# A change to a kernel

A Trainium2 kernel in Tile. Each change is traced through the code before it is run; then its result is given, and at the end why.

## The inputs

From the reference program:

~~~python
kernel_name = 'mk_recurrent_d2_jaxref_r4_4890a3'
~~~

The reference program's inputs, by name, type and shape:

~~~text
L0_attn_x: float32 [4, 1024, 512]
L0_attn_Wqkv: float32 [512, 1536]
L0_attn_bqkv: float32 [1536]
L0_attn_Wout: float32 [512, 512]
L0_attn_bout: float32 [512]
L0_attn_slopes: float32 [16]
L0_ffn_w_fc: float32 [2048, 512]
L0_ffn_w_proj: float32 [512, 2048]
L1_attn_wq: float32 [512, 512]
L1_attn_wk: float32 [512, 512]
L1_attn_wv: float32 [512, 512]
L1_attn_wo: float32 [512, 512]
L1_ffn_wq_gate: int32 [1408, 512]
L1_ffn_s_gate: float32 [1408]
L1_ffn_wq_up: int32 [1408, 512]
L1_ffn_s_up: float32 [1408]
L1_ffn_wq_down: int32 [512, 1408]
L1_ffn_s_down: float32 [512]
~~~

## The kernel

This version passes the check below. Parts that the changes do not touch are left out, as marked.

~~~python
import math
from collections import deque
from contextlib import ExitStack
import numpy as np
import concourse.bass as bass
import concourse.tile as tile
from concourse import mybir
from concourse.masks import make_identity
from concourse._compat import with_exitstack
F32 = mybir.dt.float32
F32R = mybir.dt.float32r
I32 = mybir.dt.int32
AF = mybir.ActivationFunctionType
ALU = mybir.AluOpType
AX = mybir.AxisListType
P = 128
B, N, D = 4, 1024, 512
NT = B * N
H, HD = 16, 32
KD = D // P
NTILE = NT // P
BLK = 512
TPB = BLK // P
NBLK = NT // BLK
# ... lines 25 to 27 left out
QEPS = 1e-6
@with_exitstack
def kernel_body(ctx, tc, ins, out):
    nc = tc.nc
    PSUM = bass.MemoryType.PSUM
    const = ctx.enter_context(tc.tile_pool(name="const", bufs=1))
    dram = ctx.enter_context(tc.tile_pool(name="dram", bufs=1, space=bass.MemoryType.DRAM))
# ... lines 35 to 37 left out
    def big(name):
        return psum.tile([P, 2, 512], F32, tag="big", name=name)
    def acc(name):
        return psum.tile([P, 512], F32, tag="acc", name=name)
    def tr(name):
        return psum.tile([P, 4, P], F32, tag="tr", name=name)
    x1 = dram.tile([NT, D], F32, tag="x1", name="x1")
    x1_t = x1.rearrange("(t p) d -> t p d", p=P)
    s0 = dram.tile([NT, D], F32, tag="s0", name="s0")
    s0_t = s0.rearrange("(t p) d -> t p d", p=P)
    ident = const.tile([P, P], F32, tag="ident", name="ident")
    make_identity(nc, ident)
    ones = const.tile([P, P], F32, tag="ones", name="ones")
    nc.vector.memset(ones, 1.0)
    eps5 = const.tile([P, 1], F32, tag="eps5", name="eps5")
    nc.vector.memset(eps5, 1e-5)
    eps6 = const.tile([P, 1], F32, tag="eps6", name="eps6")
    nc.vector.memset(eps6, 1e-6)
    less128 = const.tile([P, 1], F32, tag="less128", name="less128")
    nc.vector.memset(less128, -128.0)
    onesr = const.tile([P, P], F32R, tag="onesr", name="onesr")
    nc.vector.tensor_copy(onesr, ones)
    xpool = ctx.enter_context(tc.tile_pool(name="xn", bufs=2, reuse_waits="tile"))
    def xpair(name):
        return [xpool.tile([P, KD, BLK], F32, tag=f"xp{n}", name=f"{name}_{n}") for n in range(2)]
    es1 = ExitStack()
    w0 = es1.enter_context(tc.tile_pool(name="w0", bufs=1, reuse_waits="tile"))
    shared = ("wk", "wq", "wv", "wo")
    def shared_tile(tag, name):
        return w0.tile([P, KD, D], F32, tag=tag, name=name)
    layer0 = ctx.enter_context(ExitStack())
    st0 = [const.tile([P, TPB, 4], F32, tag=f"st0_{i}", name=f"st0_{i}") for i in range(NBLK)]
    st1 = const.tile([P, NTILE, 2], F32, tag="st1", name="st1")
    shift = const.tile([P, NTILE], F32, tag="shift", name="shift")
    one_i = const.tile([P, TPB], I32, tag="one_i", name="one_i")
    nc.vector.memset(one_i, 1)
    xnT_d = [dram.tile([KD, P, N], F32, tag=f"xnT{b}", name=f"xnT_d{b}") for b in range(B)]
    xp0_d = [
        [dram.tile([KD, P, BLK], F32, tag=f"xp0_{i}_{m}", name=f"xp0_d{i}_{m}") for m in range(2)]
        for i in range(NBLK)
    ]
    more_d = dram.tile([NBLK, BLK], F32, tag="more", name="more_d")
    def moments(pool, src, dst, name, pinned=False):
        n = src.shape[1] // 512
        bs = pool.tile([P, n, 6], F32, tag=f"bs{n}", name=f"bs_{name}")
        for c in range(n):
            seen = nc.vector.bn_stats(bs[:, c, :], src[:, c * 512 : (c + 1) * 512])
            if pinned:
                tc.keep_in_program_order(seen)
        nc.vector.bn_aggr(dst, bs.rearrange("p c s -> p (c s)"))
    def inv_std(v, eps):
        nc.scalar.activation(v, v, AF.Sqrt, bias=eps)
        nc.vector.reciprocal(v, v)
    def root(v, eps, pool, name, pinned=False):
        n = v.shape[1]
        w = pool.tile([P, 3, n], F32, tag="rw", name=f"rw_{name}")
        bits = pool.tile([P, n], I32, tag="rb", name=f"rb_{name}")
# ... lines 95 to 107 left out
    def norm1(blk, pool):
        ts = slice(blk * TPB, (blk + 1) * TPB)
        root(st1[:, ts, 1], 1e-5, pool, f"n{blk}", True)
        nc.vector.scalar_tensor_tensor(
            shift[:, ts], st1[:, ts, 0], -1.0, st1[:, ts, 1], ALU.mult, ALU.mult
        )
    def transpose_to(dst, src, name, on_scalar):
        t = tr(f"tr_{name}")
        for k in range(4):
            nc.tensor.transpose(t[:, k, :], src[:, k * P : (k + 1) * P], ident)
        if on_scalar:
            nc.scalar.copy(dst, t)
        else:
            nc.vector.tensor_copy(dst, t)
    NH0 = FF0 // P
    f0w = layer0.enter_context(tc.tile_pool(name="f0w", bufs=1, reuse_waits="tile"))
    f0s = layer0.enter_context(tc.tile_pool(name="f0s", bufs=2, reuse_waits="tile"))
# ... lines 125 to 129 left out
    wpj = [f0w.tile([P, D], F32R, tag=f"wpj{c}", name=f"wpj{c}") for c in range(wpj0)]
# ... lines 131 to 137 left out
    gam = {n: f0w.tile([P, 4], F32, tag=f"gam_{n}", name=f"gam_{n}") for n in chunks}
    part0 = {n: f0w.tile([P, NH0], F32, tag=f"part_{n}", name=f"part_{n}") for n in chunks}
    def raw0(n, c, use):
        w = f0s.tile([P, D], F32, tag="raw", name=f"raw_{n}{c}_{use}")
        tc.keep_in_program_order(nc.sync.dma_start(out=w, in_=chunks[n][c]))
        return w
    def magnitude(n, c, w):
        tc.keep_in_program_order(
            nc.vector.tensor_reduce(
                part0[n][:, c : c + 1], w, AX.X, ALU.add, apply_absolute_value=True
            )
        )
    def thresholds(n):
        tot = tr(f"tot_{n}")[:, 0, :]
        nc.tensor.matmul(tot[:, :NH0], lhsT=ones, rhs=part0[n], start=True, stop=True)
        g = gam[n]
        nc.vector.tensor_reduce(g[:, 0:1], tot[:, :NH0], AX.X, ALU.add)
        nc.vector.tensor_scalar(g[:, 0:1], g[:, 0:1], 1.0 / (FF0 * D), None, ALU.mult)
        nc.vector.tensor_scalar(g[:, 1:2], g[:, 0:1], QEPS, 0.5, ALU.add, ALU.mult)
        nc.vector.tensor_scalar(g[:, 2:3], g[:, 1:2], -1.0, None, ALU.mult)
        nc.vector.tensor_scalar(g[:, 3:4], g[:, 0:1], 0.5, None, ALU.mult)
    def ternary(n, c, w):
        if n == "fc":
            k, j = divmod(c, FF0 // D)
            dst = wfc[k][:, j * D : (j + 1) * D]
        else:
            dst = wpj[c]
        neg = f0s.tile([P, D], F32, tag="neg", name=f"neg_{n}{c}", bufs=1)
        tc.keep_in_program_order(
            nc.vector.tensor_scalar(neg, w, gam[n][:, 2:3], None, ALU.is_lt)
        )
        nc.vector.scalar_tensor_tensor(dst, w, gam[n][:, 1:2], neg, ALU.is_gt, ALU.subtract)
    def weights0():
        jobs = [(magnitude, n, c) for n in chunks for c in range(NH0)]
        jobs += [(ternary, "fc", c) for c in range(NH0)] + [(ternary, "pj", c) for c in range(wpj0)]
        w = raw0(*jobs[0][1:], 0)
        for m, (job, n, c) in enumerate(jobs):
            nxt = raw0(*jobs[m + 1][1:], m + 1) if m + 1 < len(jobs) else None
            if m == 2 * NH0:
                for each in chunks:
                    thresholds(each)
            job(n, c, w)
            w = nxt
            yield
    xparts = {}
    def ffn_in(blk):
        xparts[blk] = xpair(f"xp_{blk}")
        for m in range(2):
            tc.keep_in_program_order(
                nc.sync.dma_start(out=xparts[blk][m], in_=xp0_d[blk][m].rearrange("k p n -> p k n"))
            )
    with ExitStack() as es:
        psum = es.enter_context(
            tc.tile_pool(name="psum0", bufs=2, space=PSUM, reuse_waits="tile")
        )
        wp = es.enter_context(tc.tile_pool(name="a0w", bufs=1, reuse_waits="tile"))
        p2 = es.enter_context(tc.tile_pool(name="a0", bufs=2, reuse_waits="tile"))
        xt = {}
        def load_x(blk):
            for i in range(TPB):
                t = blk * TPB + i
                xt[t] = p2.tile([P, D], F32, tag="x", name=f"x0_{t}", bufs=4)
                nc.sync.dma_start(out=xt[t], in_=x_t[t])
# ... lines 201 to 204 left out
        held = [w.rearrange("p k n -> p (k n)") for j in range(2) for w in xpair(f"wqkv{j}")]
        wqkv = [w[:, : 3 * D] for w in held]
        bqk = wp.tile([P, 8], F32, tag="bqk", name="bqk")
# ... lines 208 to 215 left out
        slb = wp.tile([P, H], F32, tag="slb", name="slb")
        nc.sync.dma_start(out=slb, in_=ins["slopes"].partition_broadcast(P))
        slp = wp.tile([P, 4], F32, tag="slp", name="slp")
        nc.sync.dma_start(out=slp, in_=ins["slopes_p"])
        bdmask = wp.tile([P, P], F32, tag="bdmask", name="bdmask")
        nc.sync.dma_start(out=bdmask, in_=ins["c_bdmask"])
        kj = wp.tile([P, 1], F32, tag="kj", name="kj")
# ... lines 223 to 225 left out
        wout = wp.tile([P, KD, D], F32, tag="wout", name="wout")
        nc.sync.dma_start(out=wout, in_=ins["Wout"].rearrange("(k p) n -> p k n", p=P))
        dec = wp.tile([P, H, P], F32, tag="dec", name="dec")
        qdec = held[0][:, 3 * D :].rearrange("p (g i) -> p g i", i=P)
        kdec = wp.tile([P, H], F32, tag="kdec", name="kdec")
        blkdec = wp.tile([P, 4], F32, tag="blkdec", name="blkdec")
        state = [wp.tile([P, TPB + 1, P], F32, tag=f"st{g}", name=f"state{g}") for g in range(4)]
        xnTs, vs, oTs = {}, {}, {}
        mores = {}
        def moments0(blk):
            st = st0[blk]
            for i in range(TPB):
                t = blk * TPB + i
                moments(p2, xt[t], st[:, i, 0:2], f"a{t}", True)
            nc.vector.tensor_copy(st[:, :, 2], st[:, :, 1])
            inv_std(st[:, :, 1], eps5)
            xnTs[blk] = p2.tile([P, KD, BLK], F32, tag="xnT", name=f"xnT0_{blk}")
            norms0(blk)
        def norms0(blk):
            st = st0[blk]
            nc.vector.tensor_tensor(st[:, :, 3], st[:, :, 1], st[:, :, 1], ALU.mult)
            nc.vector.tensor_tensor(st[:, :, 3], st[:, :, 3], st[:, :, 2], ALU.mult)
            inv_std(st[:, :, 3], eps6)
            nc.gpsimd.dma_start(out=more_d[blk].rearrange("(i p) -> p i", p=P), in_=st[:, :, 3])
        def scale(blk):
            more = mores[blk] = p2.tile([P, BLK], F32, tag="s", name=f"more_{blk}")
            tc.keep_in_program_order(
                nc.sync.dma_start(out=more, in_=more_d[blk].partition_broadcast(P))
            )
            for k in range(KD):
                x = xnTs[blk][:, k, :]
                tc.keep_in_program_order(nc.gpsimd.tensor_tensor(x, x, more, ALU.mult))
        def split(blk, k):
            x = xnTs[blk][:, k, :]
            hi = p2.tile([P, BLK], F32, tag="xn", name=f"hi_{blk}_{k}")
            tc.keep_in_program_order(nc.scalar.copy(hi.bitcast(F32R), x))
            tc.keep_in_program_order(
                nc.vector.tensor_tensor(x.bitcast(F32R), x, hi, ALU.subtract)
            )
            for m, part in enumerate((hi, x)):
                tc.keep_in_program_order(nc.gpsimd.dma_start(out=xp0_d[blk][m][k], in_=part))
        def turn0(blk, i):
            st = st0[blk]
            t = blk * TPB + i
            xn = p2.tile([P, D], F32, tag="xn", name=f"xn0_{t}")
            nc.vector.tensor_scalar(
                xn, xt.pop(t), st[:, i, 0:1], st[:, i, 1:2], ALU.subtract, ALU.mult
            )
            transpose_to(xnTs[blk][:, :, i * P : (i + 1) * P], xn, f"x0_{t}", True)
        def values(blk, i):
            if i == 0:
                vs[blk] = p2.tile([P, TPB, D], F32, tag="v", name=f"v0_{blk}")
            a = acc(f"v0ps_{blk}_{i}")
            for k in range(KD):
                nc.tensor.matmul(
                    a, lhsT=xnTs[blk][:, k, i * P : (i + 1) * P], rhs=wqkv[k][:, 2 * D : 3 * D],
                    start=(k == 0), stop=(k == KD - 1),
                )
            nc.vector.tensor_tensor(vs[blk][:, i, :], a, vb, ALU.add)
        def output(blk, i):
            a = acc(f"wo0_{blk}_{i}")
            for g in range(4):
                nc.tensor.matmul(
                    a, lhsT=oTs[blk, g][:, i * P : (i + 1) * P], rhs=wout[:, g, :],
                    start=(g == 0), stop=(g == 3),
                )
            s = p2.tile([P, D], F32, tag="s", name=f"s0_{blk}_{i}")
            nc.vector.tensor_tensor(s, a, boutb, ALU.add)
            nc.sync.dma_start(out=s0_t[blk * TPB + i], in_=s)
        def project(blk, g):
            nm = f"{blk}_{g}"
            qT = p2.tile([P, BLK], F32, tag="qT", name=f"qT0_{nm}")
            kT = p2.tile([P, BLK], F32, tag="kT", name=f"kT0_{nm}")
# ... lines 299 to 308 left out
            qd = p2.tile([P, TPB, P], F32, tag="qd", name=f"qd0_{nm}")
# ... lines 310 to 314 left out
        def used(blk):
            return TPB if blk % 2 == 0 else TPB - 1
        def turn_k(blk, g, kT):
# ... lines 318 to 322 left out
            kd = p2.tile([P, TPB, P], F32, tag="kd", name=f"kd0_{nm}", bufs=1)
# ... lines 324 to 353 left out
        def scores(blk, g, qT, kT):
# ... lines 355 to 365 left out
            for pair in range(2):
                pt = p2.tile([P, 2, TPB, P], F32, tag="pt", name=f"pt0_{nm}_{pair}", bufs=3)
# ... lines 368 to 375 left out
        def outs(blk, g, qd, pts):
# ... lines 377 to 394 left out
            oTs[blk, g] = p2.tile([P, BLK], F32, tag="oT", name=f"oT0_{nm}", bufs=6)
# ... lines 396 to 398 left out
        xnTs[0] = p2.tile([P, KD, BLK], F32, tag="xnT", name="xnT0_0")
        for i in range(TPB + 1):
            if i < TPB:
                bs = p2.tile([P, 1, 6], F32, tag="bs1", name=f"bs_a{i}")
# ... lines 403 to 414 left out
        with tc.tile_pool(name="decw", bufs=1) as dp:
            cst = dp.tile([P, 3, P], F32, tag="cst", name="cst")
# ... lines 417 to 472 left out
    with ExitStack() as es:
        pp = es.enter_context(
            tc.tile_pool(name="psumf0", bufs=1, space=PSUM, reuse_waits="tile")
        )
        p2 = es.enter_context(tc.tile_pool(name="f0", bufs=2, reuse_waits="tile"))
        def tr0(name):
            return pp.tile([P, KD, P], F32, tag="tr", name=name)
        hparts, sums, mvs, x1s, xnTp = {}, {}, {}, {}, {}
        for c in range(wpj0, NH0):
            wpj.append(p2.tile([P, D], F32R, tag=f"wpj{c}", name=f"wpj{c}", bufs=1))
        rows = p2.tile([P, D], F32, tag="rows", name="rows", bufs=1)
        before = None
        def hidden(blk, c):
            nonlocal before
            xp = xparts[blk]
            a = pp.tile([P, BLK], F32, tag="fc", name=f"fc_{blk}_{c}", bufs=2)
# ... lines 489 to 494 left out
            h = p2.tile([P, BLK], F32, tag="h", name=f"h_{blk}_{c}", bufs=3)
            nc.scalar.activation(h, a, AF.Gelu, scale=gam["fc"][:, 0:1])
            hp = [
                p2.tile([P, BLK], F32R, tag=f"hp{n}", name=f"hp{n}_{blk}_{c}", bufs=10)
# ... lines 499 to 501 left out
            sq = p2.tile([P, BLK], F32, tag="sq", name=f"sq_{blk}_{c}")
            nc.scalar.activation(sq, h, AF.Square)
            nc.vector.tensor_tensor(hp[1], h, hp[0].bitcast(F32), ALU.subtract)
            if c == 0:
                sums[blk] = p2.tile([P, 2, BLK], F32, tag="sums", name=f"sums_{blk}")
            sm = sums[blk]
            if c == 1:
                nc.gpsimd.tensor_tensor(sm[:, 0, :], before[0], h, ALU.add)
                nc.vector.tensor_tensor(sm[:, 1, :], before[1], sq, ALU.add)
            elif c:
                nc.gpsimd.tensor_tensor(sm[:, 0, :], sm[:, 0, :], h, ALU.add)
                nc.vector.tensor_tensor(sm[:, 1, :], sm[:, 1, :], sq, ALU.add)
            before = h, sq
            hparts[blk, c] = hp
        def stats(blk):
            sm = sums.pop(blk)
            ms = tr0(f"ms_{blk}")[:, 0, : 2 * TPB].rearrange("p (n i) -> p n i", n=2)
            for i in range(TPB):
# ... lines 520 to 524 left out
            mv = mvs[blk] = p2.tile([P, 4, TPB], F32, tag="mv", name=f"mv_{blk}")
# ... lines 526 to 534 left out
        def proj(blk, i, c):
            t = blk * TPB + i
            if c == 0:
                ds[i] = pp.tile([P, D], F32, tag="pj", name=f"pj_{t}", bufs=5)
            for n in range(2):
                nc.tensor.matmul(
                    ds[i], lhsT=hparts[blk, c][n][:, i * P : (i + 1) * P], rhs=wpj[c],
                    start=(c == 0 and n == 0), stop=(c == NH0 - 1 and n == 1),
                )
        def gate(blk, i):
            t = blk * TPB + i
            mv = mvs[blk]
            last = blk == NBLK - 1 and i >= 2
            x = p2.tile([P, D], F32, tag="xl" if last else "xr", name=f"x0r_{t}")
            nc.sync.dma_start(out=x, in_=x_t[t])
            s = p2.tile([P, D], F32, tag="sl" if last else "s", name=f"s0_{t}")
            nc.sync.dma_start(out=s, in_=s0_t[t])
            sc = mv[:, 3, i : i + 1]
            y = p2.tile([P, D], F32, tag="y", name=f"y0_{t}")
            nc.vector.scalar_tensor_tensor(y, rows, mv[:, 0, i : i + 1], ds.pop(i), ALU.mult, ALU.add)
            th = x1s[t] = p2.tile([P, D], F32, tag="th", name=f"th0_{t}", bufs=5)
            nc.scalar.activation(th, y, AF.Tanh, scale=sc)
            nc.vector.scalar_tensor_tensor(th, th, 1.0, y, ALU.add, ALU.mult)
            nc.vector.scalar_tensor_tensor(th, th, sc, s, ALU.mult, ALU.mult)
            add, queue = (nc.vector, nc.gpsimd) if blk == NBLK - 1 else (nc.gpsimd, nc.sync)
            add.tensor_tensor(th, th, x, ALU.add)
            queue.dma_start(out=x1_t[t], in_=th)
            if blk < NBLK - 1:
                moments(p2, th, st1[:, t, :], f"c{t}")
            elif i == TPB - 1:
                for m in range(t - TPB + 1, t + 1):
                    moments(p2, x1s[m], st1[:, m, :], f"c{m}", True)
        def turn_out(blk, i):
            t = blk * TPB + i
            if i == 0:
                xnTp[blk] = p2.tile([P, KD, BLK], F32, tag="xnTp", name=f"xnTp_{blk}", bufs=1)
            xn = p2.tile([P, D], F32, tag="xn", name=f"xn1_{t}")
            nc.scalar.activation(
                xn, x1s.pop(t), AF.Identity, bias=shift[:, t : t + 1], scale=st1[:, t, 1:2]
            )
            tp = tr0(f"tr_x1_{t}")
# ... lines 576 to 578 left out
            if i == TPB - 1:
                b, h = divmod(blk, 2)
                nc.sync.dma_start(
                    out=xnT_d[b].rearrange("k p n -> p k n")[:, :, h * BLK : (h + 1) * BLK],
                    in_=xnTp.pop(blk),
                )
        es.enter_context(tc.manual_schedule(engines={mybir.EngineType.PE}))
        W = {}
        for g in range(NH0 * NBLK + 2 + 2 * TPB):
            blk, c = divmod(g, NH0)
            if g == NH0 * NBLK:
                for n in ("wk", "wq", "wv"):
                    W[n] = shared_tile(n, n)
                    tc.keep_in_program_order(
                        nc.gpsimd.dma_start(
                            out=W[n], in_=ins[n + "T"].rearrange("(k p) n -> p k n", p=P)
                        )
                    )
            if blk < NBLK:
                if c == 1 and blk + 1 < NBLK:
                    ffn_in(blk + 1)
                hidden(blk, c)
                if blk == 0 and wpj0 + c < NH0:
                    ternary("pj", wpj0 + c, raw0("pj", wpj0 + c, "f"))
            for i in range(TPB):
                q = g - 2 - 2 * i
                if 0 <= q < NH0 * NBLK:
                    proj(q // NH0, i, q % NH0)
            if c == 0 and blk == 1:
                rps = tr0("rows_ps").rearrange("p k c -> p (k c)")
                for w in range(NH0):
# ... lines 610 to 612 left out
                nc.scalar.copy(rows, rps)
            if blk and c == 1:
                stats(blk - 1)
            if blk and c % 2 and c < 2 * TPB:
                gate(blk - 1, c // 2)
            if blk and c == 12:
                norm1(blk - 1, p2)
            if 0 < blk < NBLK and c >= 14:
                turn_out(blk - 1, c - 14)
            if blk >= 2 and c in (0, 2):
                turn_out(blk - 2, 2 + c // 2)
    layer0.close()
    s1 = dram.tile([NT, D], F32, tag="s1", name="s1")
    s1_t = s1.rearrange("(t p) d -> t p d", p=P)
    sg, su, sg2, sgu = [
        const.tile([P, NH1], F32, tag=n, name=n) for n in ("sg", "su", "sg2", "sgu")
# ... lines 629 to 633 left out
    w1 = es1.enter_context(tc.tile_pool(name="a1w", bufs=1, reuse_waits="tile"))
    needed = []
# ... lines 636 to 641 left out
    def weight(stage, pool, pinned=False):
# ... lines 643 to 645 left out
        if n == "down":
            src = ins["wq_downT"][c * P : (c + 1) * P, :].rearrange("p (k n) -> p k n", n=P)
        else:
            src = ins[f"wq_{n}T"][:, c * P : (c + 1) * P].rearrange("(k p) n -> p k n", p=P)
        load = nc.sync.dma_start(out=q, in_=src)
        j = m // 4
        if j not in fours:
            tag = quads[j] if j < len(quads) else f"wf{j}"
            fours[j] = pool.tile([P, KD, D], F32, tag=tag, name=f"wf{j}")
        w = ws[n, c] = fours[j][:, m % 4, :].bitcast(F32R).rearrange("p (k n) -> p k n", n=P)
        if pinned:
            tc.keep_in_program_order(load)
        def less():
            if pinned:
                tc.keep_in_program_order(
                    nc.scalar.activation(w, q, AF.Identity, bias=less128)
                )
            else:
                nc.vector.tensor_scalar(w, q, -128.0, None, ALU.add)
        return less
    def parts1(blk, stage, pinned=False):
        b, h = divmod(blk, 2)
        xp = [a.bitcast(F32R) for a in xpair(f"xp1_{blk}")]
        for k in range(KD):
# ... lines 670 to 681 left out
    with ExitStack() as es:
        wp = es.enter_context(tc.tile_pool(name="a1c", bufs=1, reuse_waits="tile"))
        p2 = es.enter_context(tc.tile_pool(name="a1", bufs=2, reuse_waits="tile"))
        def ring(name):
            return pp.tile([P, 2, 512], F32, tag="ring", name=name, bufs=3)
        def acc1(name):
            return pp.tile([P, 512], F32, tag="acc1", name=name)
        TB = N // P
        QKS = 1.0 / math.sqrt(HD)
        xnTs, heads = {}, {}
        def load1(b):
            xnTs[b] = xpair(f"xnT1_{b}")
            for h in range(2):
                load = nc.sync.dma_start(
                    out=xnTs[b][h],
                    in_=xnT_d[b].rearrange("k p n -> p k n")[:, :, h * BLK : (h + 1) * BLK],
                )
                if b:
                    tc.keep_in_program_order(load)
        load1(0)
        cs = w1.tile([P, 2, N], F32, tag="cs", name="cs")
        nc.sync.dma_start(out=cs, in_=ins["c_rope"])
        twice = []
        turned_d = [
            dram.tile([8, 512], F32, tag=f"turned{i}", name=f"turned_d{i}") for i in range(2)
        ]
        partner = []
        for i in range(2):
            m2 = wp.tile([P, TPB, HD], F32, tag=f"m2_{i}", name=f"m2_{i}")
            nc.gpsimd.memset(m2, 0.0)
            twice.append(m2)
            rr = wp.tile([P, 512], F32, tag=f"rr_{i}", name=f"rr_{i}")
            nc.gpsimd.memset(rr, 0.0)
            partner.append(rr)
        def cols4(out, lhsT, rhs, start, stop):
            for r0 in range(0, P, HD):
                nc.tensor.matmul(
                    out[r0 : r0 + HD, :], lhsT=lhsT[:, r0 : r0 + HD], rhs=rhs,
                    start=start, stop=stop,
                )
        def late(i):
            t = NTILE - TPB + i
            x = p2.tile([P, D], F32, tag="x", name=f"x1_{t}", bufs=1)
            tc.keep_in_program_order(nc.sync.dma_start(out=x, in_=x1_t[t]))
            xn = p2.tile([P, D], F32, tag="xn", name=f"xn1_{t}", bufs=1)
            tc.keep_in_program_order(
                nc.scalar.activation(
                    xn, x, AF.Identity, bias=shift[:, t : t + 1], scale=st1[:, t, 1:2]
                )
            )
            return xn
        def late_turn(i, xn):
            cols = slice((TB - TPB + i) * P, (TB - TPB + i + 1) * P)
            tp = acc1(f"tr_x1_l{i}").rearrange("p (k c) -> p k c", c=P)
            for k in range(KD):
                nc.tensor.transpose(tp[:, k, :], xn[:, k * P : (k + 1) * P], ident)
            xt = p2.tile([P, KD, P], F32, tag="xt", name=f"xt_l{i}", bufs=1)
            nc.scalar.copy(xt, tp)
            nc.sync.dma_start(out=xnT_d[B - 1].rearrange("k p n -> p k n")[:, :, cols], in_=xt)
        def heads_in(b, g, bank, queues={}):
            nm = f"{b}_{g}"
            v = p2.tile([P, TB, P], F32, tag="v", name=f"v1_{nm}", bufs=3)
            kT = p2.tile([P, N], F32, tag="wkT", name=f"wkT1_{nm}", bufs=3)
            qT = p2.tile([P, N], F32, tag="wqT", name=f"wqT1_{nm}", bufs=3)
            heads[b, g] = v, kT, qT
            def turned(n, dst, half):
                xnT = xnTs[b][half]
                a = bank(f"{n}1_{nm}_{half}")
                for k in range(KD):
                    for j in range(2):
                        part = slice(j * 256, (j + 1) * 256)
                        cols4(
                            a[:, part], W[n][:, k, g * P : (g + 1) * P], xnT[:, k, part], k == 0 and j == 0, k == KD - 1 and j == 1,
                        )
                        if k < KD - 1 or j == 0:
                            yield
                cols = slice(half * 512, (half + 1) * 512)
                raw = p2.tile([P, 512], F32, tag="raw", name=f"raw_{n}_{nm}_{half}", bufs=3)
                nc.scalar.copy(raw, a)
                rr = partner[half]
                for r0 in range(0, P, HD):
                    swaps = (r0, r0 + HD // 4), (r0 + HD // 4, r0)
                    for queue, (d0, s0) in zip(queues.get((n, half), (nc.sync, nc.sync)), swaps):
                        queue.dma_start(
                            out=rr[d0 : d0 + HD // 4, :], in_=raw[s0 : s0 + HD // 4, :]
                        )
                nc.vector.tensor_tensor(dst[:, cols], a, cs[:, 0, cols], ALU.mult)
                nc.gpsimd.tensor_tensor(rr, rr, cs[:, 1, cols], ALU.mult)
                nc.gpsimd.tensor_tensor(dst[:, cols], dst[:, cols], rr, ALU.add)
                yield
            def straight(half):
                xnT = xnTs[b][half]
                a = bank(f"v1ps_{nm}_{half}")
                for i in range(TPB):
                    for k in range(KD):
# ... lines 777 to 779 left out
                        )
                        if k % 2 and (k < KD - 1 or i < TPB - 1):
                            yield
                nc.scalar.copy(
# ... lines 784 to 788 left out
            ]
        def total(z, part, kb, n):
            for h in range(4):
                nc.tensor.matmul(
                    z[h * HD : (h + 1) * HD, :], lhsT=ones[:, :HD], rhs=part[:, h, :],
                    start=(kb == 0), stop=(kb == n - 1),
                )
        def divide(u, yr, z):
            b, g, qh = u
            zs = p2.tile([P, 512], F32, tag="zs", name=f"zs_{b}_{g}_{qh}", bufs=1)
            nc.scalar.copy(zs, z)
            yT = p2.tile([P, 512], F32, tag=f"yT{qh}", name=f"yT_{b}_{g}_{qh}", bufs=5 + qh)
            for c in range(TPB):
                cols = slice(c * P, (c + 1) * P)
                nc.vector.reciprocal(zs[:, cols], zs[:, cols])
            nc.gpsimd.tensor_tensor(yT, yr, zs, ALU.mult)
            yTs[b][g, qh] = yT
        def wo_out(b, qh, yT, bank):
            def chain(i):
                a = bank(f"wo1_{b}_{i}")
                c0 = (i % TPB) * P
                for g in range(4):
                    for j in range(2):
                        cols = slice(j * 256, (j + 1) * 256)
                        cols4(
                            a[:, cols], yT[g, qh][:, c0 : c0 + P], W["wo"][:, g, cols],
                            g == 0 and j == 0, g == 3 and j == 1,
                        )
                        if g < 3 or j == 0:
                            yield
                so = p2.tile([P, D], F32, tag="so", name=f"so_{b}_{i}")
                nc.scalar.copy(so, a)
                nc.sync.dma_start(out=s1_t[b * TB + i], in_=so)
                yield
            return [chain(i) for i in range(qh * TPB, (qh + 1) * TPB)]
        spots = 0
        def spread(name):
            nonlocal spots
            spots += 1
            return ring(name)[:, 0, :] if spots % 2 else acc1(name)
        def advance(parts):
            nonlocal chain
            for _ in range(parts):
                if chain is not None:
                    next(chain)
        def top(u, j, pair, mx):
            b, g, qh = units[u]
            _, kT, qT = heads[b, g]
            qt, n = j // 2, j % 2
            sq = ring(f"sq_{u}_{j}_{pair}")
            q0 = qh * 512 + qt * P
            for hh in range(2):
                r = slice((2 * pair + hh) * HD, (2 * pair + hh + 1) * HD)
                nc.tensor.matmul(
                    sq[:, hh, :], lhsT=qT[r, q0 : q0 + P],
                    rhs=kT[r, n * 512 : (n + 1) * 512], start=True, stop=True,
                )
            nc.vector.tensor_reduce(mx[:, qt, 2 * pair : 2 * pair + 2, n], sq, AX.X, ALU.max)
        def turn_max(u):
            mt = p2.tile([P, TPB, HD], F32, tag="mt", name=f"mt_{u}")
            nc.vector.transpose(
                mt.rearrange("p q c -> p (q c)"), twice[u % 2].rearrange("p q c -> p (q c)")
            )
            at = turned_d[u % 2]
            to = at.rearrange("c (q i b) -> i c q b", q=TPB, i=4)
            for i in range(4):
                nc.sync.dma_start(out=to[i], in_=mt[i * HD : i * HD + 8])
            mTs[u] = p2.tile([P, 512], F32, tag="mT", name=f"mT_{u}")
            for h in range(4):
                nc.sync.dma_start(
                    out=mTs[u][h * HD : h * HD + 2, :], in_=at[2 * h : 2 * h + 2, :]
                )
        def expo(u, kb, pT):
            b, g, qh = units[u]
            _, kT, qT = heads[b, g]
            sks = [ring(f"sk_{u}_{kb}_{pair}") for pair in range(2)]
            for h in range(4):
                r = slice(h * HD, (h + 1) * HD)
                nc.tensor.matmul(
                    sks[h // 2][:, h % 2, :], lhsT=kT[r, kb * P : (kb + 1) * P],
                    rhs=qT[r, qh * 512 : (qh + 1) * 512], start=True, stop=False,
                )
            for h in range(4):
                r = slice(h * HD, h * HD + 2)
                nc.tensor.matmul(
                    sks[h // 2][:, h % 2, :], lhsT=onesr[r, :], rhs=mTs[u][r, :].bitcast(F32R),
# ... lines 875 to 880 left out
        def weigh(u, kb, pT, y):
            v = heads[units[u][0], units[u][1]][0]
            for h in range(4):
                r = slice(h * HD, (h + 1) * HD)
                nc.tensor.matmul(
                    y[r, :], lhsT=v[:, kb, r], rhs=pT[:, h, :],
                    start=(kb == 0), stop=(kb == TB - 1),
                )
        loaded = None
        def exps(e):
            if not 0 <= e < TB * nu:
                return
            u, kb = divmod(e, TB)
            pT = pTs[e] = p2.tile([P, 4, 512], F32, tag="pT", name=f"pT_{e}", bufs=3)
            expo(u, kb, pT)
            if u == nu - 2:
                return
            k0 = TB // 2 if u == nu - 1 else 0
            add = nc.vector if e + LAG >= TB * nu else nc.gpsimd
            if kb == k0 + 1:
                parts[u] = p2.tile([P, 4, 512], F32, tag="part", name=f"part_{u}")
                add.tensor_tensor(parts[u], pTs[e - 1], pT, ALU.add)
            elif kb > k0:
                add.tensor_tensor(parts[u], parts[u], pT, ALU.add)
        def raw1(name):
            return p2.tile([P, 512], F32, tag="raw", name=name, bufs=3)
        es.enter_context(tc.manual_schedule(engines={mybir.EngineType.PE}))
        units = [(b, g, qh) for b in range(B) for g in range(4) for qh in range(2)]
        nu, LAG = len(units), TB + 4
        yTs = {b: {} for b in range(B)}
        chain = None
        with tc.tile_pool(name="psumst", bufs=1, space=PSUM, reuse_waits="tile") as ps:
            banks = [ps.tile([P, 512], F32, tag=f"b{i}", name=f"first_{i}") for i in range(8)]
            firsts = [banks[i] for i in (0, 1, 5, 7, 4, 3)]
            queues = {
                ("wk", 0): (nc.sync, nc.scalar),
                ("wk", 1): (nc.sync, nc.gpsimd),
                ("wq", 0): (nc.sync, nc.scalar),
                ("wq", 1): (nc.sync, nc.gpsimd),
            }
            for m, c in enumerate(heads_in(0, 0, lambda name: firsts.pop(0), queues)):
                chain = c
                advance(8)
                if m == 3:
                    norm1(NBLK - 1, p2)
        pp = es.enter_context(
            tc.tile_pool(name="psuma", bufs=1, space=PSUM, reuse_waits="tile")
        )
        must, spare = deque(), deque()
        mx, mTs, pTs, ys, parts, lates, soon = {}, {}, {}, {}, {}, {}, {}
        for s in range(TB * nu + LAG + 1):
            e = s - LAG
            if s % (2 * TB) == 0 and s < TB * nu:
                assert not must
                n = s // (2 * TB) + 1
                if n < 4 * B:
                    b, g = divmod(n, 4)
                    two = (nc.sync, nc.gpsimd) if s == 0 else (nc.sync, nc.sync)
                    must.extend(
                        heads_in(
                            b, g, acc1, {(w, h): two for w in ("wk", "wq") for h in range(2)}
                        )
                    )
                    if g == 3 and b + 1 < B:
                        load1(b + 1)
                left = 2
            if s in soon and s < TB * nu:
                spare.extend(wo_out(*soon.pop(s), acc1))
            if s % 2 == 0:
                chain = None
                if spare and left and s < TB * nu:
                    chain = spare.popleft()
                    left -= 1
                elif must:
                    chain = must.popleft()
            if s == 2 * TB:
# ... lines 957 to 961 left out
                )
            if s % 4 == 0 and s // 4 < TPB:
                lates[s + 2] = s // 4, late(s // 4)
            if s < TB * nu:
                u, j = divmod(s, TB)
                if j == 0:
                    mx[u] = p2.tile([P, TPB, 4, 2], F32, tag="mx", name=f"mx_{u}")
                for pair in range(2):
                    top(u, j, pair, mx[u])
                if j == TB - 1:
                    m2 = twice[u % 2][:, :, :8].rearrange("p q (h c) -> p q h c", c=2)
                    w = p2.tile([P, TPB, 4, 2], F32, tag="m1", name=f"m1_{u}")
                    nc.vector.tensor_reduce(
                        w[:, :, :, 0], mx.pop(u), AX.X, ALU.max, negate=True
                    )
                    for out, sign in ((w[:, :, :, 1], -1.0), (m2[:, :, :, 0], 1.0)):
                        nc.scalar.activation(
                            out.bitcast(F32R), w[:, :, :, 0], AF.Copy, scale=sign
                        )
                    nc.vector.tensor_reduce(m2[:, :, :, 1], w, AX.X, ALU.add)
            late_exp = s >= TB * nu
            if late_exp:
                exps(e)
            if 1 <= e <= TB * nu:
                u, kb = divmod(e - 1, TB)
                if kb == 0:
                    ys[u] = pp.tile([P, 512], F32, tag="y", name=f"y_{u}")
                weigh(u, kb, pTs[e - 1], ys[u])
                if u >= nu - 2:
                    if kb == 0:
                        z_last = acc1(f"z_{u}")
                    if u < nu - 1 or kb < TB // 2:
                        total(z_last, pTs[e - 1], kb, TB)
                pTs.pop(e - 2, None)
                if kb == TB - 1:
                    yr = p2.tile([P, 512], F32, tag="yr", name=f"yr_{u}", bufs=1)
                    nc.scalar.copy(yr, ys[u])
                    ys[u] = yr
                    if u == nu - 2:
                        divide(units[u], ys.pop(u), z_last)
                        soon[s] = units[u][0], units[u][2], yTs[B - 1]
            held = 0
            zu = (s - 6) // TB - 2
            if s % TB == 0 and 0 < s <= TB * nu:
                turn_max(s // TB - 1)
            if s % TB == 6 and 0 <= zu < nu - 2:
                z = ring(f"z_{zu}")[:, 0, :] if zu == nu - 3 else acc1(f"z_{zu}")
                total(z, parts.pop(zu), 0, 1)
                divide(units[zu], ys.pop(zu), z)
                b, g, qh = units[zu]
                if g == 3:
                    soon[s + 4] = b, qh, yTs[b]
            elif s in lates:
                late_turn(*lates.pop(s))
            else:
                held = 1
                advance(1)
            if not late_exp:
                exps(e)
            advance(4 - held)
            if TB * nu - 12 <= s < TB * nu:
                nxt = weight(raw1, w0, True)
                if loaded:
                    loaded()
                loaded = nxt
                if s == TB * nu - 1:
                    loaded()
        soon = [*soon.values()]
        for new in soon:
            spare.extend(wo_out(*new, lambda name: ring(name)[:, 0, :]))
        for m, chain in enumerate(spare):
            advance(8)
            if m == 1:
                total(z_last, parts.pop(nu - 1), TB - 1, TB)
                divide(units[-1], ys.pop(nu - 1), z_last)
        xp1 = parts1(0, raw1, True)
        for chain in wo_out(*units[-1][::2], yTs[B - 1], spread):
            advance(8)
    def ffn1_slots():
        pp = es1.enter_context(
            tc.tile_pool(name="psumf1", bufs=1, space=PSUM, reuse_waits="tile")
        )
        wp = es1.enter_context(tc.tile_pool(name="f1w", bufs=1, reuse_waits="tile"))
        p2 = es1.enter_context(tc.tile_pool(name="f1", bufs=2, reuse_waits="tile"))
        es1.enter_context(tc.manual_schedule(engines={mybir.EngineType.PE}))
        def stage(name):
            return p2.tile([P, 512], F32, tag="stage", name=name, bufs=6)
        xp = xp1
        while len(ws) < len(needed):
            weight(stage, w0 if len(ws) < 4 * len(quads) else wp)()
        sdb = wp.tile([P, D], F32, tag="sdb", name="sdb")
        nc.sync.dma_start(out=sdb, in_=ins["s_down"].partition_broadcast(P))
        hparts, ds = {}, {}
        def gated(blk, c, xp):
            gu = []
            for n in ("gate", "up"):
                a = pp.tile([P, BLK], F32, tag="gu", name=f"{n}_{blk}_{c}", bufs=3)
                for k in range(KD):
                    for m in range(2):
                        nc.tensor.matmul(
                            a, lhsT=ws[n, c][:, k, :], rhs=xp[m][:, k, :],
                            start=(k == 0 and m == 0), stop=(k == KD - 1 and m == 1),
                        )
                gu.append(a)
            h = p2.tile([P, BLK], F32, tag="h", name=f"h1_{blk}_{c}", bufs=3)
            nc.scalar.activation(h, gu[0], AF.Tanh, scale=sg2[:, c : c + 1])
            nc.vector.scalar_tensor_tensor(h, h, 1.0, gu[0], ALU.add, ALU.mult)
            nc.vector.scalar_tensor_tensor(h, h, sgu[:, c : c + 1], gu[1], ALU.mult, ALU.mult)
            hp = [
                p2.tile([P, BLK], F32R, tag=f"hp{n}", name=f"hp1{n}_{blk}_{c}", bufs=10)
# ... lines 1072 to 1076 left out
        def down(blk, i, c):
            if c == 0:
                ds[i] = pp.tile([P, D], F32, tag="dn", name=f"dn_{blk}_{i}", bufs=5)
            w = ws["down", c].rearrange("p k n -> p (k n)")
            for n in range(2):
                nc.tensor.matmul(
                    ds[i], lhsT=hparts[blk, c][n][:, i * P : (i + 1) * P], rhs=w,
                    start=(c == 0 and n == 0), stop=(c == NH1 - 1 and n == 1),
                )
        def gate(blk, i):
            t = blk * TPB + i
            s = p2.tile([P, D], F32, tag="s", name=f"s1_{t}", bufs=4)
            nc.sync.dma_start(out=s, in_=s1_t[t])
            x = p2.tile([P, D], F32, tag="x", name=f"x2_{t}", bufs=4)
            nc.sync.dma_start(out=x, in_=x1_t[t])
            z = p2.tile([P, D], F32, tag="z", name=f"z1_{t}", bufs=4)
            th = p2.tile([P, D], F32, tag="th", name=f"th1_{t}", bufs=4)
            d = ds.pop(i)
            last = t == NTILE - 1
            for h in range(2 if last else 1):
                c = slice(h * D // 2, (h + 1) * D // 2) if last else slice(0, D)
                nc.vector.tensor_tensor(z[:, c], d[:, c], sdb[:, c], ALU.mult)
                nc.scalar.activation(th[:, c], z[:, c], AF.Tanh, scale=0.5)
                nc.vector.scalar_tensor_tensor(th[:, c], th[:, c], 1.0, z[:, c], ALU.add, ALU.mult)
                nc.vector.scalar_tensor_tensor(th[:, c], th[:, c], 0.5, s[:, c], ALU.mult, ALU.mult)
                (nc.vector if last else nc.gpsimd).tensor_tensor(th[:, c], th[:, c], x[:, c], ALU.add)
                nc.sync.dma_start(out=out_t[t][:, c], in_=th[:, c])
        order = [(n, c) for n in ("gate", "up", "down") for c in range(NH1)]
        most = const.tile([P, len(order)], F32, tag="most", name="most")
        for g in range(NH1 * NBLK + 2 + 2 * TPB):
            blk, c = divmod(g, NH1)
            if blk < NBLK:
                gated(blk, c, xp)
                if c == 5 and blk + 1 < NBLK:
                    nxt = parts1(blk + 1, stage)
                if c == NH1 - 1:
# ... lines 1113 to 1120 left out
            if 0 <= m < len(order):
                tc.keep_in_program_order(
                    nc.vector.tensor_reduce(
                        most[:, m : m + 1], ws[order[m]].bitcast(F32), AX.XY, ALU.max,
                        apply_absolute_value=True,
                    )
                )
            if m == len(order):
                over = const.tile([P, 1], F32, tag="over", name="over")
                nc.vector.tensor_reduce(over, most, AX.X, ALU.max)
            if m == len(order) + 2:
                tot = pp.tile([P, BLK], F32, tag="gu", name="tr_over", bufs=3)[0:1, :P]
                nc.tensor.transpose(tot, over, ident)
                top = const.tile([1, 1], F32, tag="top", name="top")
                nc.vector.tensor_reduce(top, tot, AX.X, ALU.max)
                nc.vector.tensor_scalar(top, top, 4095.5, None, ALU.is_gt)
                again = const.tile([1, 1], I32, tag="again", name="again")
                nc.vector.tensor_copy(again, top)
        return again
    def ffn1_whole():
        nonlocal psum
        psum = es1.enter_context(
            tc.tile_pool(name="psum1w", bufs=2, space=PSUM, reuse_waits="tile")
        )
        wp = es1.enter_context(tc.tile_pool(name="f1ww", bufs=1, reuse_waits="tile"))
        p2 = es1.enter_context(tc.tile_pool(name="f1wp", bufs=2, reuse_waits="tile"))
        sg = wp.tile([P, NH1], F32, tag="sg", name="sgw")
        nc.sync.dma_start(out=sg, in_=ins["s_gate"])
        su = wp.tile([P, NH1], F32, tag="su", name="suw")
        nc.sync.dma_start(out=su, in_=ins["s_up"])
        sdb = wp.tile([P, D], F32, tag="sdb", name="sdbw")
        nc.sync.dma_start(out=sdb, in_=ins["s_down"].partition_broadcast(P))
        sg2 = wp.tile([P, NH1], F32, tag="sg2", name="sg2w")
        nc.vector.tensor_scalar(sg2, sg, 0.5, None, ALU.mult)
        sgu = wp.tile([P, NH1], F32, tag="sgu", name="sguw")
        nc.vector.tensor_tensor(sgu, sg2, su, ALU.mult)
        wg, wu, wd = [], [], []
        def weight(n, c, src, lst):
            q = p2.tile([P, KD, P], I32, tag="wint", name=f"{n}_int{c}w", bufs=4)
            nc.sync.dma_start(out=q, in_=src)
            w = wp.tile([P, KD, P], F32, tag=f"w{n}{c}", name=f"w{n}{c}w")
            nc.vector.tensor_scalar(w, q, -128.0, None, ALU.add)
            lst.append(w)
        for c in range(NH1):
# ... lines 1165 to 1172 left out
        def prep2(blk):
            for i in range(TPB):
                t = blk * TPB + i
                x2[t] = p2.tile([P, D], F32, tag="x", name=f"x2_{t}w", bufs=8)
                nc.sync.dma_start(out=x2[t], in_=x1_t[t])
            xnT = p2.tile([P, KD, BLK], F32, tag="xnT", name=f"xnT2_{blk}w")
            for i in range(TPB):
                t = blk * TPB + i
                xn = p2.tile([P, D], F32, tag="xn", name=f"xn2_{t}w")
                nc.gpsimd.tensor_scalar(
                    xn, x2[t], st1[:, t, 0:1], st1[:, t, 1:2], ALU.subtract, ALU.mult
                )
# ... lines 1185 to 1189 left out
        def gated(blk, xnT):
            hs = []
            for c in range(NH1):
# ... lines 1193 to 1199 left out
                h = p2.tile([P, BLK], F32, tag="h", name=f"h1_{blk}_{c}w", bufs=13)
                nc.scalar.activation(h, gu[:, 0, :], AF.Tanh, scale=sg2[:, c : c + 1])
                nc.vector.scalar_tensor_tensor(h, h, 1.0, gu[:, 0, :], ALU.add, ALU.mult)
                nc.vector.scalar_tensor_tensor(
                    h, h, sgu[:, c : c + 1], gu[:, 1, :], ALU.mult, ALU.mult
# ... lines 1205 to 1207 left out
        def down(blk, hs):
            for i in range(TPB):
                t = blk * TPB + i
                s = p2.tile([P, D], F32, tag="s", name=f"s1_{t}w")
# ... lines 1212 to 1218 left out
                z = p2.tile([P, D], F32, tag="z", name=f"z1_{t}w")
                nc.vector.tensor_tensor(z, d, sdb, ALU.mult)
                th = p2.tile([P, D], F32, tag="th", name=f"th1_{t}w")
                nc.scalar.activation(th, z, AF.Tanh, scale=0.5)
                nc.vector.scalar_tensor_tensor(th, th, 1.0, z, ALU.add, ALU.mult)
                nc.vector.scalar_tensor_tensor(th, th, 0.5, s, ALU.mult, ALU.mult)
                nc.gpsimd.tensor_tensor(th, th, x2.pop(t), ALU.add)
# ... lines 1226 to 1246 left out
    inv = (f32(1.0) / f32(10000.0) ** (np.arange(0, HD, 2, dtype=f32) / f32(HD))).astype(f32)
# ... lines 1248 to 1262 left out
):
# ... lines 1264 to 1292 left out
    for name, v in given.items():
        v = np.ascontiguousarray(v)
        arrays[f"in_{name}"] = v
        ins[name] = nc.dram_tensor(
            f"in_{name}", v.shape, mybir.dt.from_np(v.dtype), kind="ExternalInput"
        ).ap()
    out = nc.dram_tensor("out", (NT, D), F32, kind="ExternalOutput").ap()
# ... lines 1300 to 1304 left out
~~~

## The check

Each version is built for the chip and then run in the instruction-level simulator with its race detector on. The run must end, and the outputs must be finite and agree with the reference within bounds. A version can fail by a data race, a semaphore race, a deadlock, NaN or inf, wrong values, a read of memory that it has not written, or a refusal by the build. The simulator fills memory that was never written with NaN and refuses most reads of bytes that still belong to an earlier tile. Tile gives a tile its slot at its first write; tiles of one tag take their slots in the order in which the code first writes them, while other ready work may be reordered; a deadlock over slots is found when the kernel is built.

## Change 1, to the kernel above

~~~diff
--- before.py
+++ after.py
@@ -705,6 +705,10 @@
         turned_d = [
             dram.tile([8, 512], F32, tag=f"turned{i}", name=f"turned_d{i}") for i in range(2)
         ]
+        groups_d = [dram.tile([P, 64], F32, tag=f"groups{i}", name=f"groups_d{i}") for i in range(2)]
+        inverse_d = [
+            dram.tile([2, HD, HD], F32, tag=f"inverse{i}", name=f"inverse_d{i}") for i in range(2)
+        ]
         partner = []
         for i in range(2):
             m2 = wp.tile([P, TPB, HD], F32, tag=f"m2_{i}", name=f"m2_{i}")
@@ -793,9 +797,51 @@
                     z[h * HD : (h + 1) * HD, :], lhsT=ones[:, :HD], rhs=part[:, h, :],
                     start=(kb == 0), stop=(kb == n - 1),
                 )
+        def sums_of(u, part, c):
+            if c == 0:
+                groups[u] = p2.tile([P, 64], F32, tag="groups", name=f"groups_{u}", bufs=1)
+            t = p2.tile([P, 256], F32, tag="keys", name=f"keys_{u}_{c}", bufs=1)
+            nc.vector.transpose(t, part.rearrange("p h q -> p (h q)")[:, c * 256 : (c + 1) * 256])
+            nc.vector.tensor_reduce(
+                groups[u][:, 8 * c : 8 * c + 8], t.rearrange("p (c a) -> p c a", a=HD), AX.X, ALU.add
+            )
+        def gather(u):
+            back = p2.tile([P, 64], F32, tag="back", name=f"back_{u}", bufs=1)
+            nc.vector.transpose(back, groups.pop(u))
+            at = groups_d[u % 2]
+            nc.sync.dma_start(out=at, in_=back)
+            sides[u] = p2.tile([P, 256], F32, tag="keys", name=f"sides_{u}", bufs=1)
+            nc.sync.dma_start(
+                out=sides[u][:HD, :].rearrange("c (i x) -> c i x", i=4),
+                in_=at.rearrange("(i c) x -> c i x", i=4),
+            )
+        def invert(u):
+            b, g, qh = units[u]
+            inv = p2.tile([P, 64], F32, tag="inv", name=f"inv_{u}", bufs=1)
+            nc.vector.tensor_reduce(
+                inv[:HD, :], sides.pop(u)[:HD, :].rearrange("c (i x) -> c x i", i=4), AX.X, ALU.add
+            )
+            nc.vector.reciprocal(inv[:HD, :], inv[:HD, :])
+            at = inverse_d[u % 2]
+            nc.sync.dma_start(
+                out=at.rearrange("a c b -> c a b"),
+                in_=inv[:HD, :].rearrange("c (a b) -> c a b", a=2),
+            )
+            zss[u] = p2.tile([P, 512], F32, tag="zs", name=f"zs_{b}_{g}_{qh}", bufs=1)
+            for h in range(4):
+                row = at[h // 2, 16 * (h % 2) : 16 * (h % 2) + 16, :]
+                nc.sync.dma_start(
+                    out=zss[u][h * HD : (h + 1) * HD, :],
+                    in_=row.rearrange("c b -> (c b)").partition_broadcast(HD),
+                )
+        def times(u, yr):
+            b, g, qh = units[u]
+            yT = p2.tile([P, 512], F32, tag=f"yT{qh}", name=f"yT_{b}_{g}_{qh}", bufs=5 + qh)
+            nc.gpsimd.tensor_tensor(yT, yr, zss.pop(u), ALU.mult)
+            yTs[b][g, qh] = yT
         def divide(u, yr, z):
             b, g, qh = u
-            zs = p2.tile([P, 512], F32, tag="zs", name=f"zs_{b}_{g}_{qh}", bufs=1)
+            zs = p2.tile([P, 512], F32, tag="mT", name=f"zs_{b}_{g}_{qh}")
             nc.scalar.copy(zs, z)
             yT = p2.tile([P, 512], F32, tag=f"yT{qh}", name=f"yT_{b}_{g}_{qh}", bufs=5 + qh)
             for c in range(TPB):
@@ -927,6 +973,7 @@
             tc.tile_pool(name="psuma", bufs=1, space=PSUM, reuse_waits="tile")
         )
         must, spare = deque(), deque()
+        groups, sides, zss = {}, {}, {}
         mx, mTs, pTs, ys, parts, lates, soon = {}, {}, {}, {}, {}, {}, {}
         for s in range(TB * nu + LAG + 1):
             e = s - LAG
@@ -979,6 +1026,24 @@
                             out.bitcast(F32R), w[:, :, :, 0], AF.Copy, scale=sign
                         )
                     nc.vector.tensor_reduce(m2[:, :, :, 1], w, AX.X, ALU.add)
+            zu, at = divmod(s - 6, TB)
+            zu -= 2
+            for u, i in ((zu, at), (zu - 1, at + TB)):
+                if 0 <= u < nu - 2:
+                    if i < 4:
+                        for c in (2 * i, 2 * i + 1):
+                            sums_of(u, parts[u], c)
+                        if i == 3:
+                            parts.pop(u)
+                    elif i == 4:
+                        gather(u)
+                    elif i == 6:
+                        invert(u)
+                    elif i == 8:
+                        times(u, ys.pop(u))
+                        b, g, qh = units[u]
+                        if g == 3:
+                            soon[s + 2] = b, qh, yTs[b]
             late_exp = s >= TB * nu
             if late_exp:
                 exps(e)
@@ -994,24 +1059,16 @@
                         total(z_last, pTs[e - 1], kb, TB)
                 pTs.pop(e - 2, None)
                 if kb == TB - 1:
-                    yr = p2.tile([P, 512], F32, tag="yr", name=f"yr_{u}", bufs=1)
+                    yr = p2.tile([P, 512], F32, tag="yr", name=f"yr_{u}")
                     nc.scalar.copy(yr, ys[u])
                     ys[u] = yr
                     if u == nu - 2:
                         divide(units[u], ys.pop(u), z_last)
                         soon[s] = units[u][0], units[u][2], yTs[B - 1]
             held = 0
-            zu = (s - 6) // TB - 2
             if s % TB == 0 and 0 < s <= TB * nu:
                 turn_max(s // TB - 1)
-            if s % TB == 6 and 0 <= zu < nu - 2:
-                z = ring(f"z_{zu}")[:, 0, :] if zu == nu - 3 else acc1(f"z_{zu}")
-                total(z, parts.pop(zu), 0, 1)
-                divide(units[zu], ys.pop(zu), z)
-                b, g, qh = units[zu]
-                if g == 3:
-                    soon[s + 4] = b, qh, yTs[b]
-            elif s in lates:
+            if s in lates:
                 late_turn(*lates.pop(s))
             else:
                 held = 1
~~~

### Trace

1. The diff, hunk by hunk.
   - Hunk 1: adds DRAM tiles `groups_d[0..1]` of [128, 64] and `inverse_d[0..1]` of [2, 32, 32].
   - Hunk 2: adds `sums_of`, `gather`, `invert` and `times`. Their new `p2` tags are `groups`, `keys`, `back` and `inv`, all bufs=1. `zs` is now written by `invert`, and the `zs` of `divide` moves to tag `mT` (two slots).
   - Hunk 3: adds the dicts `groups, sides, zss`.
   - Hunk 4: per step `s`, sums run at i=0..3, `gather` at i=4, `invert` at i=6 and `times` at i=8. `soon[s + 2]` is set after `times`.
   - Hunk 5: `yr` goes from one slot to two. The branch `if s % TB == 6 ...`, with its ring or `acc1` denominator, `divide` and `soon[s + 4]`, is removed.

2. Constants: TB=8, nu=32, LAG=12, and the loop runs s=0..268. `zu, at = divmod(s - 6, TB); zu -= 2` gives at=0 at s=8u+22. Sums therefore run at 8u+22..8u+25, `gather` at 8u+26, `invert` at 8u+28 and `times` at 8u+30. The last unit, u=29, reaches `times` at s=262, inside the loop.

3. Are the inputs present by then? `parts[u]` gets its last add at e=8u+7, s=8u+19. `ys[u] = yr` is set at e-1=8u+7, s=8u+20. Both precede s=8u+22. `parts[u+2]` is first written at s=8u+29, after the sums of u. `yr_{u+2}` comes at s=8u+36, after `times(u)` at 8u+30. Both two-slot rings hold.

4. One-slot tags. `keys` takes eight tiles, then `sides` at 8u+26, read at 8u+28; the next unit's `keys` starts at 8u+30. `groups` is read at 8u+26. `zs` is written at 8u+28 and read at 8u+30. No later tile of these tags is written ahead of an earlier tile's last reader.

5. Is the arithmetic right? A 32x32-block transpose followed by the sum over `a` leaves in `groups[32i+r, C]` block i's sum for column 32C+r. The second transpose gives `back[32i+c, 32a+r]` for C=32a+c. `sides` places c on the partitions, and the sum over i leaves the total in `inv[c, (a r)]`. Row `at[h // 2, 16*(h % 2) : +16]` is C=16h..16h+15, which is head h's 512 queries. Every element read was written: `inv[:HD]` and `sides[:HD]` only. The operands are SBUF or DRAM, so nothing sends GpSimd or DMA to PSUM. The DRAM round trips are whole tiles whose accesses Tile orders.

6. Tag `mT` under `divide`. `zs_30` is written at s=260 and takes the slot of `mT_30`, whose last reader is e=247, s=259. `zs_31` comes in the tail, after e=255 has read `mT_31`. This closes.

7. Space: `groups` 256, `back` 256, `inv` 256, `keys` 1024 and a second `yr` 2048 add 3840 bytes per partition. No total of this pool is formed here.

8. What does moving `soon` do to the `wo` chains? Before, u=22 was entered at s=8*22+26=202; now it is entered at s=8*22+30+2=208. `wo_out` returns four chains per unit. Each chain has eight yields, and a step advances four, so a chain takes two steps. Spare chains are limited by `left`, reset to 2 at each s divisible by 16 below 256, and by `s < TB * nu`.
   - b=0, new: u=6 at s=80 and u=7 at s=88, eight chains. Two start in each of the periods 80, 96, 112 and 128, so they are done by 131.
   - yT reuse: `yT0` of u=10 is written at s=110, after the qh=0 chains end at 99. `yT1` of u=13 comes at s=134, after 131. This closes.
   - b=1: entered at 144 and 152, using periods 144, 160, 176 and 192. Done.
   - b=2: entered at 208 and 216, using periods 208, 224 and 240. Three periods start only six chains of eight.

9. Check of the old count: entered at 202, `left` was still 2 from s=192, so starts came at 202, 204 and then in periods 208, 224 and 240, eight in all. The old code left nothing in `spare` at the end of the loop. The new code leaves two chains of u=23 (b=2, qh=1), both created with `wo_out(*soon.pop(s), acc1)`.

10. Where do those two run? After s=256 neither `spare` (guarded by `s < TB * nu`) nor the empty `must` gives a chain. The tail does `spare.extend(wo_out(*new, lambda name: ring(name)[:, 0, :]))`, which appends the u=30 chains behind them. Then `for m, chain in enumerate(spare): advance(8)` runs the leftovers as m=0 and m=1. A generator calls `a = bank(...)` only at its first `next`, so their `acc1` tiles come here.

11. Who owns the `acc1` slot at that point? `acc1` is `pp.tile([P, 512], F32, tag="acc1", name=name)` in pool `psuma` with bufs=1. Three two-bank `ring` tiles, one `acc1` and one `y` make 6+1+1=8 banks, so it has one slot. At e-1=248, s=261, `z_last = acc1(f"z_{u}")` creates `z_31`, and `total(z_last, ..., kb, TB)` writes it for kb=0..3, s=261..264. Its closing `total(z_last, parts.pop(nu - 1), TB - 1, TB)` and its reader, `nc.scalar.copy(zs, z)` in `divide`, stand under `if m == 1:`, after `advance(8)`.

12. So the first matmul of chain m=0 needs the slot of `z_31`. That slot is free only once `divide` has read it, after the closing `total`. That `total` is a PE instruction after the chains of m=0 and m=1, and PE is under `tc.manual_schedule(engines={mybir.EngineType.PE})`, which keeps code order. The chain waits for the slot and the slot waits for a matmul behind the chain. In the old order the first two tail chains used `ring`, so no such cycle existed.

13. Could the leftover tile get the slot before `z_31`? Tiles of one tag are first written in code order, and `z_31` is written at s=261, before the tail. No reordering opens the cycle.

14. Weighing: the dataflow of the new denominators closes in steps 3 to 6, and the space in step 7 stays unsummed. The certain fault is in steps 8 to 12: six extra steps of delay push two `acc1` chains past the loop, where `z_31` holds the only `acc1` bank. The forecast is a slot deadlock, found when the kernel is built.

Verdict before the run: it deadlocks (chance of passing: 4 in 100).

### Result

The version deadlocked.

~~~text
DeadlockException: Deadlock detected!
Tile yT_3_2_1_23303 (needed by I-23304, InstTensorTensor from kernel.py::840) is waiting for a slot of tag 'yT1' of pool 'a1' (bufs=6); all of that tag's slots are held by yT_2_0_1_18158, yT_2_1_1_19087, yT_2_2_1_20016, yT_2_3_1_20945, yT_3_0_1_21874, yT_3_1_1_22760.
Tile wo1_2_6_23429 (needed by I-23430, InstMatmult from kernel.py::722) is waiting for a slot of tag 'acc1' of pool 'psuma' (bufs=1); all of that tag's slots are held by z_31_23298.
If the tiles on a line above must be live at the same time, raise bufs= for their tag or give some of them another tag.
  line 1357, in kernel: with tile.TileContext(nc) as tc:
~~~

## Trying a fix

Steps 8 to 12 found this. The acc1 line is their cycle: wo1_2_6 is the first leftover chain, and z_31 holds the one slot. The yT1 line follows: four yT_2 tiles still await both chains, so yT_3_2_1 finds six slots held. Both chains must run before s=253.

~~~diff
--- before.py
+++ after.py
@@ -991,5 +991,5 @@
                     if g == 3 and b + 1 < B:
                         load1(b + 1)
-                left = 2
+                left = 2 if n < 4 * B else 4
             if s in soon and s < TB * nu:
                 spare.extend(wo_out(*soon.pop(s), acc1))
~~~

At s=240 no heads are added, so four spare chains fit at 240, 242, 244 and 246. With 208 and 224 that makes eight, ending at 247, before z_30 takes acc1 at 253 and yT_3_2_1 is written at 262. The tail again holds only ring chains. The risk is a second fault hidden by the deadlock, in the new DRAM round trips or the pinned weight loads from s=244. A pass is likely. Chance of passing: 86 in 100.

The patched version passed the check.

The run confirms that four starts from s=240 remove the deadlock, though not on a chip, where the patched version was not run. The patch cures the fault and keeps the new denominators. "Both chains must run before s=253" holds only for chains kept on `acc1` in the loop; the `ring` bank in the tail was another place to mend, untested. "The tail again holds only ring chains" is true of `spare` alone: the last four use `spread`, which alternates with `acc1`.

## Why change 1 failed

The deciding rule is that, where PE keeps code order, a tile whose first write is a PE instruction never gets a slot if every slot of its tag is held by tiles whose release needs PE work that stands later in that order. The slot count is in the message, and the order comes from `tc.manual_schedule(engines={mybir.EngineType.PE})`. Before the change, the earlier `soon` entry let the quota start all eight chains inside the loop, so `spare` was empty when the tail began.

On a chip. The build stops while the instructions are being ordered, so no program exists and nothing reaches a chip.

The trace in hindsight. The forecast of a slot deadlock was right. Steps 8 to 12 hold and decided it. Step 8 tested `yT` reuse by numbers at the b=0 to b=1 change, but not at b=2 to b=3, so the trace did not reach the wait for a `yT1` slot. The patched version keeps the new denominator path and passes, which supports steps 3 to 6 in the simulator and shows that the space which step 7 did not total is enough.

To carry over. When a change delays work fed through a per-period quota, count the starts to the end of the loop; then check whether leftovers run while other tiles hold every slot of their tag and are released only after instructions that a kept engine order places behind them.
